# Extra semaphore waits in the hand-ordered tail of the last head group, on the ACT and DVE queues (split of z, causal probabilities)

A Trainium2 kernel in raw Bass, reviewed for correctness before it was run.

## The reference

~~~python
import numpy as np
import jax
import jax.numpy as jnp
def _softmax(x, axis=-1):
    return jax.nn.softmax(x, axis=axis)
def _gelu(x):
    return jax.nn.gelu(x, approximate=True)
def _silu(x):
    return jax.nn.silu(x)
def _sigmoid(x):
    return jax.nn.sigmoid(x)
def _layernorm(x, axis=-1, eps=1e-05):
    m = jnp.mean(x, axis=axis, keepdims=True)
    v = jnp.var(x, axis=axis, keepdims=True)
    return (x - m) / jnp.sqrt(v + eps)
def _scatter_add(tgt, idx, src, axis=0):
    return tgt.at[idx].add(src)
def _segment_sum(src, seg, n):
    return jax.ops.segment_sum(src, seg, n)
kernel_name = 'mk_adaln_d1_jaxref_r8_8339ff'
def setup_inputs(seed: int=0):
    np.random.seed(seed)
    _w = jnp.asarray
    def _L0_attn_setup():
        import jax, jax.numpy as jnp
        import numpy as np
        from jax import lax
        H, KVH, D, CHUNK = (32, 8, 128, 128)
        ROPE_THETA = 10000.0
        RMS_EPS = 1e-05
        def _rope_tables(L):
            inv_freq = 1.0 / ROPE_THETA ** (jnp.arange(0, D, 2, dtype=jnp.float32) / D)
            ang = jnp.arange(L, dtype=jnp.float32)[:, None] * inv_freq
            cos = jnp.concatenate([jnp.cos(ang), jnp.cos(ang)], axis=-1)[:, None, :]
            sin = jnp.concatenate([jnp.sin(ang), jnp.sin(ang)], axis=-1)[:, None, :]
            return (cos, sin)
        def _apply_rope(x, cos, sin):
            half = D // 2
            rot = jnp.concatenate([-x[..., half:], x[..., :half]], axis=-1)
            return x * cos + rot * sin
        key = jax.random.key(seed)
        ks = jax.random.split(key, 10)
        B, L, HID = (1, 512, 512)
        s = lambda fan: 1.0 / np.sqrt(fan)
        return {'hidden_states': jax.random.normal(ks[0], (B, L, HID), jnp.float32), 'Wq': jax.random.normal(ks[1], (H * D, HID), jnp.float32) * s(HID), 'Wk': jax.random.normal(ks[2], (KVH * D, HID), jnp.float32) * s(HID), 'Wv': jax.random.normal(ks[3], (KVH * D, HID), jnp.float32) * s(HID), 'Wo': jax.random.normal(ks[4], (HID, H * D), jnp.float32) * s(H * D), 'Wg': jax.random.normal(ks[5], (H * D, HID), jnp.float32) * (s(HID) * 2 ** (-2.5)), 'Win': jax.random.normal(ks[6], (H, HID), jnp.float32) * s(HID), 'dt_bias': jnp.zeros((H,), jnp.float32), 'A_log_bias': jnp.log(jax.random.uniform(ks[7], (H,), jnp.float32, 1.0, 16.0)), 'gnorm_w': jnp.ones((D,), jnp.float32)}
    _L0_attn_in = _L0_attn_setup()
    def _L0_ffn_setup():
        import jax, jax.numpy as jnp
        import numpy as np
        HIDDEN = 512
        INTER = 1376
        key = jax.random.key(seed)
        k0, k1, k2, k3 = jax.random.split(key, 4)
        scale_h = 1.0 / np.sqrt(HIDDEN)
        scale_i = 1.0 / np.sqrt(INTER)
        return {'x': jax.random.normal(k0, (4, 32, HIDDEN), dtype=jnp.float32), 'w_gate': jax.random.normal(k1, (INTER, HIDDEN), dtype=jnp.float32) * scale_h, 'w_up': jax.random.normal(k2, (INTER, HIDDEN), dtype=jnp.float32) * scale_h, 'w_down': jax.random.normal(k3, (HIDDEN, INTER), dtype=jnp.float32) * scale_i}
    _L0_ffn_in = _L0_ffn_setup()
    _L0_c = _w((lambda *s: np.random.randn(*s).astype(np.float32) * 0.05)(4, 512))
    _L0_wmod = _w((lambda *s: np.random.randn(*s).astype(np.float32) * 0.05)(512, 6 * 512) * 512 ** (-0.5))
    _d = {'L0_attn_hidden_states': _L0_attn_in['hidden_states'], 'L0_attn_Wq': _L0_attn_in['Wq'], 'L0_attn_Wk': _L0_attn_in['Wk'], 'L0_attn_Wv': _L0_attn_in['Wv'], 'L0_attn_Wo': _L0_attn_in['Wo'], 'L0_attn_Wg': _L0_attn_in['Wg'], 'L0_attn_Win': _L0_attn_in['Win'], 'L0_attn_dt_bias': _L0_attn_in['dt_bias'], 'L0_attn_A_log_bias': _L0_attn_in['A_log_bias'], 'L0_attn_gnorm_w': _L0_attn_in['gnorm_w'], 'L0_ffn_w_gate': _L0_ffn_in['w_gate'], 'L0_ffn_w_up': _L0_ffn_in['w_up'], 'L0_ffn_w_down': _L0_ffn_in['w_down'], 'L0_c': _L0_c, 'L0_wmod': _L0_wmod}
    _x0 = _d['L0_attn_hidden_states']
    _d['L0_attn_hidden_states'] = jax.random.normal(jax.random.fold_in(jax.random.key(seed), 1), (4, 256, 512), dtype=_x0.dtype)
    del _x0
    return _d
def reference(L0_attn_hidden_states, L0_attn_Wq, L0_attn_Wk, L0_attn_Wv, L0_attn_Wo, L0_attn_Wg, L0_attn_Win, L0_attn_dt_bias, L0_attn_A_log_bias, L0_attn_gnorm_w, L0_ffn_w_gate, L0_ffn_w_up, L0_ffn_w_down, L0_c, L0_wmod):
    def _L0_attn_ref(hidden_states, Wq, Wk, Wv, Wo, Wg, Win, dt_bias, A_log_bias, gnorm_w):
        import jax, jax.numpy as jnp
        import numpy as np
        from jax import lax
        H, KVH, D, CHUNK = (32, 8, 128, 128)
        ROPE_THETA = 10000.0
        RMS_EPS = 1e-05
        def _rope_tables(L):
            inv_freq = 1.0 / ROPE_THETA ** (jnp.arange(0, D, 2, dtype=jnp.float32) / D)
            ang = jnp.arange(L, dtype=jnp.float32)[:, None] * inv_freq
            cos = jnp.concatenate([jnp.cos(ang), jnp.cos(ang)], axis=-1)[:, None, :]
            sin = jnp.concatenate([jnp.sin(ang), jnp.sin(ang)], axis=-1)[:, None, :]
            return (cos, sin)
        def _apply_rope(x, cos, sin):
            half = D // 2
            rot = jnp.concatenate([-x[..., half:], x[..., :half]], axis=-1)
            return x * cos + rot * sin
        B, L, HID = hidden_states.shape
        NC = L // CHUNK
        q = (hidden_states @ Wq.T).reshape(B, L, H, D)
        k = (hidden_states @ Wk.T).reshape(B, L, KVH, D)
        v = (hidden_states @ Wv.T).reshape(B, L, KVH, D)
        cos, sin = _rope_tables(L)
        q = _apply_rope(q, cos, sin)
        k = _apply_rope(k, cos, sin)
        k = jnp.repeat(k, H // KVH, axis=2)
        v = jnp.repeat(v, H // KVH, axis=2)
        dt = jax.nn.softplus(hidden_states @ Win.T + dt_bias)
        A = -jnp.exp(A_log_bias)
        g = dt * A
        def chunked(t):
            return t.transpose(0, 2, 1, 3).reshape(B, H, NC, CHUNK, D)
        qc, kc = (chunked(q), chunked(k))
        xc = chunked(v * dt[..., None])
        gc = g.transpose(0, 2, 1).reshape(B, H, NC, CHUNK)
        G = jnp.cumsum(gc, axis=-1)
        scores = jnp.einsum('bhnid,bhnjd->bhnij', qc, kc)
        idx = jnp.arange(CHUNK)
        causal = idx[:, None] >= idx[None, :]
        decay = jnp.where(causal, jnp.exp(G[..., :, None] - G[..., None, :]), 0.0)
        y_intra = jnp.einsum('bhnij,bhnjd->bhnid', scores * decay, xc)
        Glast = G[..., -1:]
        k_dec = kc * jnp.exp(Glast - G)[..., None]
        cstates = jnp.einsum('bhnjd,bhnje->bhnde', k_dec, xc)
        chunk_decay = jnp.exp(G[..., -1])
        def step(state, inp):
            dec, cs = inp
            return (state * dec + cs, state)
        init = jnp.zeros((B, H, D, D), hidden_states.dtype)
        _, prev = lax.scan(step, init, (chunk_decay.transpose(2, 0, 1)[..., None, None], cstates.transpose(2, 0, 1, 3, 4)))
        prev = prev.transpose(1, 2, 0, 3, 4)
        y_inter = jnp.einsum('bhnid,bhnde->bhnie', qc * jnp.exp(G)[..., None], prev)
        y = (y_intra + y_inter).reshape(B, H, L, D).transpose(0, 2, 1, 3)
        rms = jnp.sqrt(jnp.mean(jnp.square(y), axis=-1, keepdims=True) + RMS_EPS)
        y = y / rms * gnorm_w
        gate = (hidden_states @ Wg.T).reshape(B, L, H, D)
        y = y * (gate * jax.nn.sigmoid(gate))
        return y.reshape(B, L, H * D) @ Wo.T
    def _L0_ffn_ref(x, w_gate, w_up, w_down):
        import jax, jax.numpy as jnp
        import numpy as np
        HIDDEN = 512
        INTER = 1376
        gate = jax.nn.silu(jnp.einsum('bsh,ih->bsi', x, w_gate))
        up = jnp.einsum('bsh,ih->bsi', x, w_up)
        return jnp.einsum('bsi,hi->bsh', gate * up, w_down)
    x = L0_attn_hidden_states
    mod = (_silu(L0_c) @ L0_wmod).reshape(L0_c.shape[0], 6, 1, -1)
    sa, ca, ga, sb, cb, gb = (mod[:, 0], mod[:, 1], mod[:, 2], mod[:, 3], mod[:, 4], mod[:, 5])
    ga = (2 * (ga >= 0) - 1) * jnp.maximum(jnp.abs(ga), 0.25)
    gb = (2 * (gb >= 0) - 1) * jnp.maximum(jnp.abs(gb), 0.25)
    h = _layernorm(x, axis=-1) * (1 + ca) + sa
    x = x + ga * _L0_attn_ref(h, L0_attn_Wq, L0_attn_Wk, L0_attn_Wv, L0_attn_Wo, L0_attn_Wg, L0_attn_Win, L0_attn_dt_bias, L0_attn_A_log_bias, L0_attn_gnorm_w)
    h = _layernorm(x, axis=-1) * (1 + cb) + sb
    x = x + gb * _L0_ffn_ref(h, L0_ffn_w_gate, L0_ffn_w_up, L0_ffn_w_down)
    return x
_drawn_inputs = setup_inputs
def setup_inputs(seed=0):
    import zlib
    import numpy as np
    out = dict(_drawn_inputs(seed))
    spreads = {'L0_attn_dt_bias': (0.0, 0.1), 'L0_attn_gnorm_w': (1.0, 0.2)}
    factors = {}
    for name, (base, spread) in spreads.items():
        noise = np.random.default_rng([zlib.crc32(name.encode()), seed]).standard_normal(out[name].shape)
        drawn = base * np.exp(spread * noise) if base else spread * noise
        out[name] = jnp.asarray(drawn.astype(out[name].dtype))
    for name, factor in factors.items():
        out[name] = (out[name] * factor).astype(out[name].dtype)
    return out
~~~

## The kernel before

This version failed with a data race:

~~~text
RaceCondition: Single-core race (core 0)
WRITE(z_hi) without proper synchronization with prior op READ(z_hi) which is PE instruction #3606, but this WRITE is only synchronized with PE instructions through #3603.
Prior Instruction I-1615 :  PE Matmult out=[dt.float32@ps_o_set:[[512, 128], [1, 512]]] in=[dt.float32r@wo_lo_set:[[2048, 128], [1, 512]], dt.float32r@z_hi_set:[[512, 128], [1, 128]]] start_tensor_calc=False stop_tensor_calc=False tile_size=(128, 128) tile_position=(0, 0) 
Current Instruction I-3349 : ACT Activation wait:S[z_done]>=62 out=[dt.float32r@z_hi_set:[[512, 128], [1, 512]]] in=[dt.float32@z_set:[[512, 128], [1, 512]], 0, 1, 0] func=ActivationFunctionType.Copy  update:S[zhi_done]++1
~~~

Parts that the change does not touch are left out, as marked.

~~~python
import math
from contextlib import ExitStack
import concourse.bass as bass
from concourse import mybir
ALU = mybir.AluOpType
ACT = mybir.ActivationFunctionType
F32 = mybir.dt.float32
F32R = mybir.dt.float32r
P = 128
B, L, HID = 4, 256, 512
H, KVH, D = 32, 8, 128
CHUNK = 128
INTER = 1376
EPS = 1e-5
GRP = H // KVH
KT = HID // P
NT = B * L // P
CPB = L // CHUNK
IT = -(-INTER // P)
HALF = B * L // 2
assert CHUNK == P and D == P and CPB == 2 and HALF == 512 and GRP == 4 and NT == 8
C_ID, C_COST, C_SINT, C_COS, C_SIN, C_TRI, C_SEL, C_END = 0, 128, 384, 640, 896, 1152, 1280, 1288
LANE = 32
EXP_CAP = 1e18
MASKED = -1e30
POOL_TILES = 7
FIRST_W = 2
W_ORDER = list(range(IT)) + list(range(FIRST_W))
FFN = [(i, it, half) for i, it in enumerate(W_ORDER)
       for half in ((0,) if i < FIRST_W else (1,) if i >= IT else (0, 1))]
LAST_OF = {i: max(e for e, f in enumerate(FFN) if f[0] == i) for i in range(len(W_ORDER))}
EARLY_E = 3
POOL_W = 3
TILE = 4 * HID
LN_SETS = ((0, 2), (2, 2), (4, 2), (6, 1), (7, 1))
POOL_SETS = 2
D_FIRST = 3
SERIES, INNER = (13, 11, 9, 7, 5, 3), 3
CHAIN_ABS = 3
CHAIN_SQUARE = CHAIN_ABS + 4
CHAIN_G = CHAIN_SQUARE + 1 + len(SERIES) + 4
CHAIN_DIFF = CHAIN_G + 1
CHAIN_END = CHAIN_DIFF + 1
GUARD_END = 4
SA, CA, GA, SB, CB, GB = range(6)
MODS = (SA, CA, GA, GB, SB, CB)
# ... lines 47 to 54 left out
def build(nc, x_in, cT_in, wmod_in, wq_in, wg_in, wkv_in, wo_in, win_in, rows_in, gnorm_in,
          wgu_in, wd_in, cst_in, out):
    modrow = nc.dram_tensor("modrow", (2, B * HID), F32, kind="Internal").ap()
    gT_dram = nc.dram_tensor("gT_dram", (H, B * L), F32, kind="Internal").ap()
    with ExitStack() as outer:
        place = {}
        def sb(name, shape, dt=F32, side=None):
            tensor = outer.enter_context(nc.sbuf_tensor(name, shape, dt, side=side))
# ... lines 63 to 78 left out
class Norm:
    def __init__(self, ctx, nc, tag, rows, x1, hT_hi, hT_lo, shift, scale, ident, banks,
                 in_place, hf, rows_given=False):
        def sb(name, shape, dt=F32):
            return ctx.enter_context(nc.sbuf_tensor(name + tag, shape, dt))
        def sem(name):
            return ctx.enter_context(nc.semaphore(name + tag))
# ... lines 86 to 163 left out
def layer(nc, ctx, place, cst, x1, hT_hi, hT_lo, tok, modT, gnorm, ident, modrow, gT_dram,
          x_in, cT_in, wmod_in, wq_in, wg_in, wkv_in, wo_in, win_in, rows_in,
          gnorm_in, cst_in, wgu_in, wd_in, out, norm_rows, raw_pair):
    with ExitStack() as inner:
        def sb(name, shape, dt=F32, side=None):
            tensor = ctx.enter_context(nc.sbuf_tensor(name, shape, dt, side=side))
# ... lines 170 to 173 left out
        def ps(name):
            return ctx.enter_context(nc.psum_tensor(name, [P, HALF], F32))
        def sem(name):
            return ctx.enter_context(nc.semaphore(name))
# ... lines 178 to 206 left out
        pairs = [ctx.enter_context(nc.psum_tensor(n, [P, 2, HALF], F32)) for n in ("ps_q_gt", "ps_kv_x")]
# ... lines 208 to 259 left out
        D_AT_ONCE = len(raw_d) - 4
# ... lines 261 to 292 left out
        ss_ready = sem("ss_ready")
        o_ready = sem("o_ready")
        swap_done = sem("swap_done")
        qsin_done = sem("qsin_done")
# ... lines 297 to 313 left out
        phi_done = sem("phi_done")
        plo_done = sem("plo_done")
        prob_done = sem("prob_done")
        sq_done = sem("sq_done")
# ... lines 318 to 528 left out
        def _(pe):
# ... lines 530 to 572 left out
            def out_product(g, t):
# ... lines 574 to 577 left out
                for h in range(GRP):
                    if h == 2 and t <= 1:
                        pe.wait_ge(wo_late, g + (t + 1))
                    last = three_products(nc.tensor, ps_o[:], z_hi[:, h], z_lo[:, h],
                                          wo_hi[:, h], wo_lo[:, h], h == 0, h == GRP - 1)
                last.then_inc(o_ready, 1)
            def mod_rows(m):
                pe.wait_ge(mod_loaded[m], 16)
# ... lines 586 to 671 left out
            def y_product(g, t):
# ... lines 673 to 681 left out
                nc.tensor.matmul(ps_y[:], v_lo[:, b % 2, c], p_hi, start=False, stop=False)
                pe.wait_ge(plo_done, g * 8 + (t + 1))
                nc.tensor.matmul(ps_y[:], v_hi[:, b % 2, c], p_lo, start=False, stop=True)\
                    .then_inc(y_ready, 1)
# ... lines 686 to 815 left out
        def _(act):
# ... lines 817 to 918 left out
            act.wait_ge(ones_done, 1)
            def squares(g, t):
                act.wait_ge(y_ready, g * 8 + (t + 1))
                nc.scalar.activation(sq_sum[:], ps_y[0:64], ACT.Square)
                nc.scalar.activation(sq_top[:], ps_y[64:128], ACT.Square).then_inc(sq_done, 1)
            def inverse_rms(g, t):
                act.wait_ge(ss_ready, g * 8 + (t + 1))
                nc.scalar.activation(rms[:], ps_ss[:], ACT.Ln, bias=eps_col[:], scale=1.0 / D)\
                    .then_inc(lnss_done, 1)
                act.wait_ge(lnss_done, g * 8 + (t + 1))
                nc.scalar.activation(rms[:], rms[:], ACT.Exp, scale=-0.5).then_inc(rms_done, 1)
            def split_head_hi(g, j):
                act.wait_ge(wh_loaded, g * 128 + 32 * (j + 1))
                nc.scalar.activation(wq_hi[:, j], raw_q[:], ACT.Copy)
                nc.scalar.activation(wg_hi[:, j], raw_g[:], ACT.Copy).then_inc(wh_hi_done, 1)
            def split_kv_hi(g):
                act.wait_ge(kv_loaded, g * 16 + 16)
                nc.scalar.activation(wkv_hi[:], raw_kv[:], ACT.Copy).then_inc(kv_hi_done, 1)
            def split_o_hi(g):
                act.wait_ge(o_ready, g * 8 + 1)
                act.wait_ge(wo_loaded, g * 16 + 16)
                nc.scalar.activation(wo_hi[:, 0:2], raw_o[:, 0:2], ACT.Copy).then_inc(wo_hi_done, 1)
            def split_late_o_hi(g):
                nc.scalar.activation(wo_hi[:, 2:4], raw_o[:, 2:4], ACT.Copy).then_inc(wo_late_hi, 1)
            def split_prob_hi(g, t):
                act.wait_ge(prob_done, g * 8 + (t + 1))
                nc.scalar.activation(prob_hi[:], prob[:], ACT.Copy).then_inc(phi_done, 1)
            def split_z_hi(g, t):
                act.wait_ge(z_done, g * 8 + (t + 1))
                nc.scalar.activation(z_hi[:], z[:], ACT.Copy).then_inc(zhi_done, 1)
            def step(g, t, project, next_batch, next_group):
                b, c = t // 2, t % 2
                swap(g, t)
                squares(g, t)
                if next_group and 1 <= t <= GRP:
                    split_head_hi(g + 1, t - 1)
                if next_group and t == GRP + 1:
                    split_kv_hi(g + 1)
                round_squares(g, t)
                if c == 1:
                    copy_kT(g, b)
                decays(g, t + 1)
                if t == 0:
                    split_o_hi(g)
                exp_gate(g, t)
                if t == 0:
                    split_late_o_hi(g)
                if c == 0:
                    sigmoid(g, t)
                    copy_v(g, b)
                    inverse_rms(g, t)
                    split_prob_hi(g, t + 1)
                    split_z_hi(g, t)
                    exp_g(g, b)
                else:
                    inverse_rms(g, t)
                    split_prob_hi(g, t + 1)
                    split_z_hi(g, t)
                    sigmoid(g, t)
            def squares_whole(g, t):
                act.wait_ge(y_ready, g * 8 + (t + 1))
                act.wait_ge(ss_ready, g * 8 + t)
                nc.scalar.activation(sq_whole[:], ps_y[:], ACT.Square).then_inc(sq_done, 1)
            def split_w_hi(i):
                act.wait_ge(w_loaded[i % 2], 16 * (i // 2 + 1))
                if i >= 2:
                    act.wait_ge(up_ready, LAST_OF[i - 2] + 1)
                nc.scalar.activation(w_hi[:, i % 2], raw_w[i % 2][:], ACT.Copy).then_inc(whi_done, 1)
            def ln_rstd(s):
                first, count = LN_SETS[s]
                span = slice(first, first + count)
                act.wait_ge(var2_done, s + 1)
                nc.scalar.activation(var[:, span], var[:, span], ACT.Ln).then_inc(lnvar2_done, 1)
                act.wait_ge(lnvar2_done, s + 1)
                nc.scalar.activation(rstd[:, span], var[:, span], ACT.Exp, scale=-0.5).then_inc(rstd2_done, 1)
            def ln_modulate(s):
                first, count = LN_SETS[s]
                b = first // CPB
                act.wait_ge(turned2, s + 1)
                if s >= 2:
                    act.wait_ge(lo2_done[0 if s < POOL_SETS + 2 else 1], s - 1 if s < POOL_SETS + 2 else s - 1 - POOL_SETS)
                bank = (pairs[0], pairs[0], pairs[1], ps_s[:].unsqueeze(1), ps_y[:].unsqueeze(1))[s]
                for k in range(KT):
                    last = nc.scalar.activation(
                        hf2[:, s % 2, k, 0:count * P].rearrange("p (c i) -> p c i", c=count),
                        bank[:, 0:count, k * P:(k + 1) * P], ACT.Identity,
                        bias=modT[:, 2, k, b:b + 1], scale=modT[:, 3, k, b:b + 1])
                last.then_inc(hf2_done, 1)
            def ffn_exp(e):
                act.wait_ge(gate_ready, e + 1)
                if e >= 2:
                    act.wait_ge(alo_done, e - 1)
                nc.scalar.activation(prod[e % 2], ps_g, ACT.Exp, scale=-1.0).then_inc(fexp_done, 1)
            def ffn_sigmoid(e):
                act.wait_ge(fcap_done, e + 1)
                nc.scalar.activation(prod[e % 2], prod[e % 2], ACT.Ln, bias=1.0).then_inc(flog_done, 1)
                act.wait_ge(flog_done, e + 1)
                nc.scalar.activation(prod[e % 2], prod[e % 2], ACT.Exp, scale=-1.0).then_inc(fsig_done, 1)
            def ffn_silu(e):
                act.wait_ge(gate_ready, e + 1)
                act.wait_ge(alo_done, e - 1)
                nc.scalar.activation(prod[e % 2], ps_g, ACT.Silu).then_inc(gate_used, 1)
            def ffn_hi(e):
                i, it, half = FFN[e]
                act.wait_ge(prod_done, e + 1)
                nc.scalar.activation(a_hi[it, half][:], prod[e % 2], ACT.Copy).then_inc(ahi_done, 1)
            def split_d_hi(k):
                act.wait_ge(d_loaded[0 if k < D_AT_ONCE else 1 + (k - D_AT_ONCE) // 2],
                            16 * D_AT_ONCE if k < D_AT_ONCE else 32)
                nc.scalar.activation(d_hi[k], raw_d[k][:] if k < D_AT_ONCE else raw_d[k], ACT.Copy)\
                    .then_inc(dhi_done, 1)
            groups(act, step, lambda t: None)
            g = KVH - 1
            split_w_hi(0)
            copy_v(g, 2)
            decays(g, 5)
            squares_whole(g, 4)
            ln_rstd(0)
            split_w_hi(1)
            split_prob_hi(g, 5)
            inverse_rms(g, 4)
            exp_g(g, 2)
            squares_whole(g, 5)
            ln_modulate(0)
            copy_kT(g, 2)
            split_z_hi(g, 4)
            ln_rstd(1)
            decays(g, 6)
            inverse_rms(g, 5)
            decays(g, 7)
            split_prob_hi(g, 6)
            split_z_hi(g, 5)
            ln_modulate(1)
            squares_whole(g, 6)
            split_prob_hi(g, 7)
            inverse_rms(g, 6)
            split_z_hi(g, 6)
            ffn_exp(0)
            squares_whole(g, 7)
            ffn_sigmoid(0)
            ln_rstd(2)
            split_w_hi(2)
            inverse_rms(g, 7)
            ffn_hi(0)
            split_z_hi(g, 7)
            ffn_exp(1)
            ffn_sigmoid(1)
            ln_rstd(3)
            ffn_hi(1)
            ln_modulate(2)
            ln_rstd(4)
            ln_modulate(3)
            ffn_exp(2)
            ln_modulate(4)
            split_w_hi(3)
            ffn_sigmoid(2)
            ffn_hi(2)
            for e in range(EARLY_E, len(FFN)):
                i, it, half = FFN[e]
                ffn_silu(e)
                if e > EARLY_E and e == LAST_OF[i - 1] + 1 and i + 1 < len(W_ORDER):
                    split_w_hi(i + 1)
                ffn_hi(e)
                if e == len(FFN) - 4:
                    for k in range(D_FIRST):
                        split_d_hi(k)
            act.wait_ge(up_ready, len(FFN))
            for k in range(D_FIRST, IT):
                split_d_hi(k)
        @block.vector
        def _(dve):
            def split_head_hi(g, j):
                dve.wait_ge(wh_loaded, g * 128 + 32 * (j + 1))
                split_hi(nc.vector, wq_hi[:, j], raw_q[:])
                split_hi(nc.vector, wg_hi[:, j], raw_g[:]).then_inc(wh_hi_done, 1)
            def split_head_lo_g(g, j):
                dve.wait_ge(wh_hi_done, g * 4 + (j + 1))
                split_lo(nc.vector, wg_lo[:, j], raw_g[:], wg_hi[:, j])
            def split_head_lo_q(g, j):
                split_lo(nc.vector, wq_lo[:, j], raw_q[:], wq_hi[:, j]).then_inc(wh_split, 1)
            def split_head(g, j):
                split_head_hi(g, j)
                split_head_lo_g(g, j)
                split_head_lo_q(g, j)
            def split_kv_hi(g):
                dve.wait_ge(kv_loaded, g * 16 + 16)
                split_hi(nc.vector, wkv_hi[:], raw_kv[:]).then_inc(kv_hi_done, 1)
            def split_kv_lo(g):
                dve.wait_ge(kv_hi_done, g + 1)
                split_lo(nc.vector, wkv_lo[:], raw_kv[:], wkv_hi[:]).then_inc(kv_split, 1)
            def split_o_lo(g):
                dve.wait_ge(wo_hi_done, g + 1)
                split_lo(nc.vector, wo_lo[:, 0:2], raw_o[:, 0:2], wo_hi[:, 0:2]).then_inc(wo_split, 1)
            def copy_scalars(g, b, first=False):
                t0 = (b + 1) % B * CPB
                if first:
                    dve.wait_ge(chain, CHAIN_END)
                nc.vector.tensor_copy(scal[:, t0:t0 + CPB],
                                      tok[:, t0:t0 + CPB, :, group_slice(g, b, GRP)])\
                    .then_inc(scal_done, 1)
            def split_v_lo(g, b):
                bn = (b + 1) % B
                dve.wait_ge(v_done, g * 4 + (b + 2))
                ps_v = ps_kv.rearrange("p (c d) -> p c d", c=CPB)[:, :, D:2 * D]
                split_lo(nc.vector, v_lo[:, bn % 2], ps_v, v_hi[:, bn % 2]).then_inc(vlo_done, 1)
            def rotate_k(g, b, t=0):
                ps_k = ps_kv.rearrange("p (c d) -> p c d", c=CPB)
                dve.wait_ge(v_done, g * 4 + (b + 2))
                if b >= 0:
                    dve.wait_ge(rope_done, g * 8 + min(t + 4, NT))
                nc.vector.tensor_tensor(k_cos, ps_k[:, :, 0:D], cos_k, ALU.mult)
                nc.vector.tensor_tensor(k_sin[:, :, 0:64], ps_k[:, :, 64:128], sin_k[:, :, 0:64],
                                        ALU.mult)
                nc.vector.tensor_tensor(k_sin[:, :, 64:128], ps_k[:, :, 0:64], sin_k[:, :, 64:128],
                                        ALU.mult).then_inc(kparts_done, 1)
                dve.wait_ge(kparts_done, g * 4 + (b + 2))
                nc.vector.tensor_tensor(kr[:], k_cos, k_sin, ALU.add)\
                    .then_inc(kr_done, 1)
            def rotate_q_cos(g, t):
                if t % 2 == 1 or t == -4:
                    dve.wait_ge(kr_done, g * 4 + (max(t, -2) // 2 + 2))
                dve.wait_ge(swap_done, g * 8 + (t + 5))
                nc.vector.tensor_tensor(q_cos[:].rearrange("p (b i) -> p b i", b=2),
                                        ps_q.rearrange("p (b i) -> p b i", b=2), cosT, ALU.mult)\
                    .then_inc(qcos_done, 1)
            def rotate_q_add(g, t):
                half, j = (t // 4 + 1) % 2, t % 4
                dve.wait_ge(qcos_done, g * 8 + (t + 5))
                dve.wait_ge(qsin_done, g * 8 + (t + 5))
                nc.vector.tensor_tensor(qT[:, half, j], q_cos[:], q_sin[:], ALU.add)\
                    .then_inc(rope_done, 1)
            def cap(g, t):
                dve.wait_ge(esig_done, g * 8 + (t + 5))
                nc.vector.tensor_scalar(sig[:], sig[:], EXP_CAP, None, ALU.min).then_inc(cap_done, 1)
            def gate(g, t):
                half, j = (t // 4 + 1) % 2, t % 4
                dve.wait_ge(sig_done, g * 8 + (t + 5))
                nc.vector.scalar_tensor_tensor(sg[:, half, j], ps_g, gnorm[:], sig[:],
                                               ALU.mult, ALU.mult).then_inc(sg_done, 1)
            def add_out(g, t):
                dve.wait_ge(o_ready, g * 8 + (t + 1))
                nc.vector.tensor_tensor(x1[:, (t - 1) % NT], x1[:, (t - 1) % NT], ps_o[:], ALU.add)\
                    .then_inc(sums_done, 1)
            def softplus_before_exp():
                dve.wait_ge(z_ready, 1)
                nc.vector.tensor_tensor(z1, ps_z, rows[:, 0].unsqueeze(1).broadcast_to([P, NT, H]),
                                        ALU.add).then_inc(chain, 1)
                dve.wait_ge(chain, 1)
                nc.vector.tensor_scalar(za, z1, -1.0, None, ALU.mult).then_inc(chain, 1)
                dve.wait_ge(chain, 2)
                nc.vector.tensor_tensor(za, za, z1, ALU.max).then_inc(chain, 1)
            def softplus_argument_of_series():
                dve.wait_ge(exp_done, 1)
                nc.vector.tensor_scalar(zs2, za, 2.0, None, ALU.add).then_inc(chain, 1)
                dve.wait_ge(chain, CHAIN_ABS + 1)
                nc.vector.reciprocal(zs, zs2).then_inc(chain, 1)
                dve.wait_ge(chain, CHAIN_ABS + 2)
                nc.vector.tensor_tensor(zs, zs, za, ALU.mult).then_inc(chain, 1)
                dve.wait_ge(chain, CHAIN_ABS + 3)
                nc.vector.tensor_tensor(zs2, zs, zs, ALU.mult).then_inc(chain, 1)
            def softplus_series(part):
                if part == 0:
                    dve.wait_ge(chain, CHAIN_SQUARE)
                    nc.vector.tensor_scalar(zq, zs2, 1.0 / 15, None, ALU.mult).then_inc(chain, 1)
                    dve.wait_ge(chain, CHAIN_SQUARE + 1)
                for n in range(INNER) if part == 0 else range(INNER, len(SERIES)):
                    odd = SERIES[n]
                    nc.vector.scalar_tensor_tensor(zq, zq, 1.0 / odd, zs2, ALU.add, ALU.mult)\
                        .then_inc(chain, 1)
                    dve.wait_ge(chain, CHAIN_SQUARE + 2 + n)
# ... lines 1189 to 1322 left out
                nc.vector.tensor_tensor(sq_sum[:], sq_sum[:], sq_top[:], ALU.add).then_inc(sqsum_done, 1)
            def gated_y(g, t):
                half = t // 4
                dve.wait_ge(zlo_done, g * 8 + (t + 1))
                dve.wait_ge(sg_done, g * 8 + (4 * half + 4))
                nc.vector.tensor_tensor(z[:], ps_y[:].rearrange("p (h i) -> p h i", h=GRP),
                                        sg[:, half, :, rows_of(t)], ALU.mult).then_inc(zz_done, 1)
                dve.wait_ge(sqhi_done, g * 8 + (t + 1))
                split_lo(nc.vector, sq_parts[64:128], sq_sum[:], sq_parts[0:64]).then_inc(sqlo_done, 1)
            def split_prob_lo(g, t, tail=False):
                if tail:
                    dve.wait_ge(prob_done, g * 8 + (t + 1))
                    split_hi(nc.vector, prob_hi[:], prob[:]).then_inc(phi_done, 1)
                dve.wait_ge(phi_done, g * 8 + (t + 1))
                split_lo(nc.vector, prob_lo[:], prob[:], prob_hi[:]).then_inc(plo_done, 1)
            def normed_z(g, t):
                dve.wait_ge(zz_done, g * 8 + (t + 1))
                dve.wait_ge(rms_done, g * 8 + (t + 1))
                nc.vector.tensor_tensor(z[:], z[:], rms[:].rearrange("p (h i) -> p h i", h=GRP),
                                        ALU.mult).then_inc(z_done, 1)
            def split_z_lo(g, t):
                dve.wait_ge(zhi_done, g * 8 + (t + 2))
                split_lo(nc.vector, z_lo[:], z[:], z_hi[:]).then_inc(zlo_done, 1)
            def step(g, t, project, next_batch, next_group):
                b, c = t // 2, t % 2
                heads, keys = next_group and 1 <= t <= GRP, next_group and t == GRP + 1
                gate(g, t - 1)
                if c == 1:
                    split_v_lo(g, b)
                    rotate_k(g, b, t)
                rotate_q_cos(g, t)
                if c == 0:
                    cross_probabilities(g, t)
                sum_squares(g, t)
                rotate_q_add(g, t)
                gated_y(g, t)
                add_out(g, t)
                if heads:
                    split_head_lo_g(g + 1, t - 1)
                    split_head_lo_q(g + 1, t - 1)
                if keys:
                    split_kv_lo(g + 1)
                if c == 0:
                    copy_scalars(g, b)
                if t == 0:
                    split_o_lo(g)
                if c == 0:
                    cap(g, t)
                probabilities(g, t + 1)
                if c == 1:
                    cap(g, t)
                normed_z(g, t)
                split_prob_lo(g, t + 1)
                split_z_lo(g, t)
            def gate_y(g, t):
                dve.wait_ge(sq_done, g * 8 + (t + 1))
                dve.wait_ge(zlo_done, g * 8 + (t + 1))
                dve.wait_ge(sg_done, g * 8 + 8)
                nc.vector.tensor_tensor(z[:], ps_y[:].rearrange("p (h i) -> p h i", h=GRP),
                                        sg[:, 1, :, rows_of(t)], ALU.mult).then_inc(zz_done, 1)
            def ln_stats(t):
                if t < POOL_TILES:
                    dve.wait_ge(residual[0], t + 1)
                else:
                    dve.wait_ge(residual[1], t - POOL_TILES + 1)
                nc.vector.bn_stats(stats[:, t], x1[:, t]).then_inc(stats2_done, 1)
                dve.wait_ge(stats2_done, t + 1)
                nc.vector.bn_aggr(mv[:, t], stats[:, t]).then_inc(mv2_done, 1)
            def ln_variance(s):
                first, count = LN_SETS[s]
                span = slice(first, first + count)
                dve.wait_ge(mv2_done, first + count)
                nc.vector.tensor_scalar(var[:, span], mv[:, span, 1], EPS, None, ALU.add).then_inc(var2_done, 1)
            def ln_normalise(s):
                first, count = LN_SETS[s]
                dve.wait_ge(rstd2_done, s + 1)
                if s >= 2:
                    dve.wait_ge(turned2, s - 1)
                for t in range(first, first + count):
                    nc.vector.tensor_scalar(xn2[:, t % 4], x1[:, t], mv[:, t, 0:1], rstd[:, t:t + 1],
                                            ALU.subtract, ALU.mult).then_inc(xn2_done, 1)
            def ln_cut(s):
                first, count = LN_SETS[s]
                return slice(first * P, (first + count) * P), hf2[:, s % 2, :, 0:count * P]
            def ln_hi(s):
                at, full = ln_cut(s)
                dve.wait_ge(hf2_done, s + 1)
                if s >= 2:
                    dve.wait_ge(kv_ready, KVH * B)
                split_hi(nc.vector, hT_hi[:, :, at], full).then_inc(hi2_done, 1)
            def ln_lo(s):
                at, full = ln_cut(s)
                dve.wait_ge(hi2_done, s + 1)
                split_lo(nc.vector, hT_lo[:, :, at], full, hT_hi[:, :, at]).then_inc(lo2_done[1], 1)
            def split_w_lo(i):
                dve.wait_ge(whi_done, i + 1)
                split_lo(nc.vector, w_lo[:, i % 2], raw_w[i % 2][:], w_hi[:, i % 2]).then_inc(wlo_done[1], 1)
            def ffn_cap(e):
                dve.wait_ge(fexp_done, e + 1)
                nc.vector.tensor_scalar(prod[e % 2], prod[e % 2], EXP_CAP, None, ALU.min)\
                    .then_inc(fcap_done, 1)
            def ffn_gated(e):
                dve.wait_ge(fsig_done, e + 1)
                nc.vector.tensor_tensor(prod[e % 2], ps_g, prod[e % 2], ALU.mult).then_inc(gate_used, 1)
            def ffn_prod(e):
                dve.wait_ge(gate_used, e + 1)
                dve.wait_ge(up_ready, e + 1)
                nc.vector.tensor_tensor(prod[e % 2], ps_q, prod[e % 2], ALU.mult).then_inc(prod_done, 1)
            def ffn_lo(e):
                i, it, half = FFN[e]
                dve.wait_ge(ahi_done, e + 1)
                split_lo(nc.vector, a_lo[it, half][:], prod[e % 2], a_hi[it, half][:]).then_inc(alo_done, 1)
            def split_d_lo(k):
                dve.wait_ge(dhi_done, k + 1)
                split_lo(nc.vector, d_lo[k], raw_d[k][:] if k < D_AT_ONCE else raw_d[k], d_hi[k])\
                    .then_inc(dlo_done, 1)
            probabilities(0, 0)
            split_prob_lo(0, 0, True)
            groups(dve, step, lambda t: None)
            g = KVH - 1
            ln_stats(0)
            gate(g, 3)
            ln_stats(1)
            gate_y(g, 4)
            ln_variance(0)
            probabilities(g, 5)
            add_out(g, 4)
            cross_probabilities(g, 4)
            split_prob_lo(g, 5)
            ln_normalise(0)
            split_v_lo(g, 2)
            rotate_k(g, 2, 4)
            ln_stats(2)
            normed_z(g, 4)
            copy_scalars(g, 2)
            ln_stats(3)
            ln_hi(0)
            ln_variance(1)
            split_z_lo(g, 4)
            ln_normalise(1)
            gate_y(g, 5)
            probabilities(g, 6)
            normed_z(g, 5)
            add_out(g, 5)
            split_prob_lo(g, 6)
            split_z_lo(g, 5)
            probabilities(g, 7)
            ln_hi(1)
            gate_y(g, 6)
            cross_probabilities(g, 6)
            add_out(g, 6)
            split_prob_lo(g, 7)
            ln_stats(4)
            normed_z(g, 6)
            ln_stats(5)
            ln_variance(2)
            split_z_lo(g, 6)
            ffn_cap(0)
            gate_y(g, 7)
            ffn_gated(0)
            ln_normalise(2)
            ffn_prod(0)
            normed_z(g, 7)
            ffn_lo(0)
            add_out(g, 7)
            split_z_lo(g, 7)
            ffn_cap(1)
            ln_stats(6)
            ln_variance(3)
            ffn_gated(1)
            add_out(g, 8)
            dve.wait_ge(sums_done, KVH * NT + 1)
            dve.wait_ge(ga_loaded, 16)
            scale_sum(nc.vector, 1, NT - 1)
            add_x(nc.vector, dve, 1, NT - 1, 0)
            ffn_prod(1)
            ln_normalise(3)
            ln_stats(7)
            ln_variance(4)
            ffn_lo(1)
            ln_hi(2)
            ln_normalise(4)
            ln_lo(2)
            ln_hi(3)
            ln_lo(3)
            ffn_cap(2)
            ln_hi(4)
            ln_lo(4)
            ffn_gated(2)
            split_w_lo(3)
            ffn_prod(2)
            ffn_lo(2)
            for e in range(EARLY_E, len(FFN)):
                i, it, half = FFN[e]
                ffn_prod(e)
                if e > EARLY_E and e == LAST_OF[i - 1] + 1 and i + 1 < len(W_ORDER):
                    split_w_lo(i + 1)
                ffn_lo(e)
                if e == len(FFN) - 4:
                    for k in range(D_FIRST):
                        split_d_lo(k)
            for k in range(D_FIRST, IT):
                split_d_lo(k)
            dve.wait_ge(gb_loaded, 16)
            for t in range(NT):
                dve.wait_ge(down_ready, t + 1)
                if t >= 2:
                    dve.wait_ge(out_stored[t % 2], 16 * (t // 2))
                nc.vector.tensor_tensor(res[t % 2][:], down_bank(t), grow[:, t // CPB], ALU.mult)\
                    .then_inc(res_scaled, 1)
                dve.wait_ge(res_scaled, t + 1)
                nc.vector.tensor_tensor(res[t % 2][:], res[t % 2][:], x1[:, t], ALU.add).then_inc(res_done, 1)
        @block.gpsimd
        def _(pool):
            def mask(g, b):
                cells = dec[:, (b + 1) % 2].rearrange("p h c i -> p (h c) i")
                pool.wait_ge(expg_done, g * 4 + (b + 2))
                nc.gpsimd.tensor_tensor(cells, cells,
                                        future[:].unsqueeze(1).broadcast_to([P, GRP * CPB, CHUNK]),
                                        ALU.add).then_inc(mask_done, 1)
            def split_late_o(g):
                pool.wait_ge(wo_late_hi, g + 1)
                split_lo(nc.gpsimd, wo_lo[:, 2:4], raw_o[:, 2:4], wo_hi[:, 2:4]).then_inc(wo_late, 1)
            def rotate_q_sin(g, t):
                pool.wait_ge(swap_done, g * 8 + (t + 5))
                q2 = q_sin[:].rearrange("p (b i) -> p b i", b=2)
                nc.gpsimd.tensor_tensor(q2, q2, sinT, ALU.mult).then_inc(qsin_done, 1)
            nc.gpsimd.memset(silu_c, 0.0).then_inc(silu_zero, 1)
            nc.gpsimd.memset(eps_col[:], EPS)
            nc.gpsimd.memset(future[:], 0.0).then_inc(future_done, 1)
            nc.gpsimd.memset(ones[:].bitcast(F32), 1.0).then_inc(ones_done, 1)
            nc.gpsimd.memset(wo_hi[:].bitcast(F32), 0.0)
            nc.gpsimd.memset(wo_lo[:, 0:2].bitcast(F32), 0.0).then_inc(wo_split, 1)
            nc.gpsimd.memset(wo_lo[:, 2:4].bitcast(F32), 0.0).then_inc(wo_late, 1)
            nc.gpsimd.memset(z_hi[:].bitcast(F32), 0.0).then_inc(zhi_done, 1)
            nc.gpsimd.memset(z_lo[:].bitcast(F32), 0.0).then_inc(zlo_done, 1)
            pool.wait_ge(future_done, 1)
            nc.gpsimd.affine_select(out=future[:], in_=future[:], compare_op=ALU.is_ge, fill=MASKED,
                                    base=0, pattern=[[1, CHUNK]], channel_multiplier=-1)\
                .then_inc(future_done, 1)
            for t in range(NT):
                norm.pool_split_lo(pool, t)
            pool.wait_ge(tables_loaded, 16)
            for t in range(-4, 0):
                rotate_q_sin(0, t)
                if t == -2:
                    pool.wait_ge(rows_ready, KT * len(MODS))
                    nc.gpsimd.memset(x1[:], 0.0).then_inc(zeros_done, 1)
            def step(g, t, project, next_batch, next_group):
                b, c = t // 2, t % 2
                if project:
                    rotate_q_sin(g, t)
                if t == 0:
                    split_late_o(g)
                if c == 0 and next_batch:
                    mask(g, b)
            def residual_tile(t):
                pool.wait_ge(sums_done, KVH * NT - (NT - 1) + t + 1)
                pool.wait_ge(ga_loaded, 16)
                scale_sum(nc.gpsimd, 0, t)
                add_x(nc.gpsimd, pool, 0, t, t)
            def split_w_lo(i):
                pool.wait_ge(whi_done, i + 1)
                split_lo(nc.gpsimd, w_lo[:, i % 2], raw_w[i % 2][:], w_hi[:, i % 2]).then_inc(wlo_done[0], 1)
            def ln_lo(s):
                first, count = LN_SETS[s]
                at, full = slice(first * P, (first + count) * P), hf2[:, s % 2, :, 0:count * P]
                pool.wait_ge(hi2_done, s + 1)
                split_lo(nc.gpsimd, hT_lo[:, :, at], full, hT_hi[:, :, at]).then_inc(lo2_done[0], 1)
            def between(t):
                if t in (2, 3):
                    residual_tile(t - 2)
# ... lines 1595 to 1606 left out
def constants():
# ... lines 1608 to 1610 left out
    cst[:, C_SEL:C_SEL + B] = np.tile(np.eye(LANE)[:, 0:B], (P // LANE, 1))
# ... lines 1612 to 1621 left out
def kernel(L0_attn_hidden_states, L0_attn_Wq, L0_attn_Wk, L0_attn_Wv, L0_attn_Wo, L0_attn_Wg,
# ... lines 1623 to 1653 left out
    args = {name: nc.dram_tensor(name, a.shape, F32, kind="ExternalInput").ap()
            for name, a in arrays.items()}
    out = nc.dram_tensor("out", (NT, P, HID), F32, kind="ExternalOutput").ap()
# ... lines 1657 to 1660 left out
~~~

## The change

The last four tiles of group 7 run in a hand-written order that interleaves attention with the second layer norm and the first FFN tiles, so the ordering that `step` gave implicitly has to be stated. On ACT, each overwrite of `z_hi` first waits until the output product that reads the previous `z_hi` has signalled `o_ready`. On DVE, each new `probabilities` call first waits until the low-part split of the previous `prob` has signalled `plo_done`. No arithmetic, buffer or instruction order is changed.

~~~diff
--- before.py
+++ after.py
@@ -1040,27 +1040,31 @@
             exp_g(g, 2)
             squares_whole(g, 5)
             ln_modulate(0)
             copy_kT(g, 2)
+            act.wait_ge(o_ready, g * 8 + 5)
             split_z_hi(g, 4)
             ln_rstd(1)
             decays(g, 6)
             inverse_rms(g, 5)
             decays(g, 7)
             split_prob_hi(g, 6)
+            act.wait_ge(o_ready, g * 8 + 6)
             split_z_hi(g, 5)
             ln_modulate(1)
             squares_whole(g, 6)
             split_prob_hi(g, 7)
             inverse_rms(g, 6)
+            act.wait_ge(o_ready, g * 8 + 7)
             split_z_hi(g, 6)
             ffn_exp(0)
             squares_whole(g, 7)
             ffn_sigmoid(0)
             ln_rstd(2)
             split_w_hi(2)
             inverse_rms(g, 7)
             ffn_hi(0)
+            act.wait_ge(o_ready, g * 8 + 8)
             split_z_hi(g, 7)
             ffn_exp(1)
             ffn_sigmoid(1)
             ln_rstd(3)
@@ -1444,8 +1448,9 @@
             gate(g, 3)
             ln_stats(1)
             gate_y(g, 4)
             ln_variance(0)
+            dve.wait_ge(plo_done, g * 8 + 5)
             probabilities(g, 5)
             add_out(g, 4)
             cross_probabilities(g, 4)
             split_prob_lo(g, 5)
@@ -1460,13 +1465,15 @@
             ln_variance(1)
             split_z_lo(g, 4)
             ln_normalise(1)
             gate_y(g, 5)
+            dve.wait_ge(plo_done, g * 8 + 6)
             probabilities(g, 6)
             normed_z(g, 5)
             add_out(g, 5)
             split_prob_lo(g, 6)
             split_z_lo(g, 5)
+            dve.wait_ge(plo_done, g * 8 + 7)
             probabilities(g, 7)
             ln_hi(1)
             gate_y(g, 6)
             cross_probabilities(g, 6)
~~~

## The check

The check is the build for the chip, then a run in the instruction-level simulator with its race detector on. The run must end, and the outputs must be finite and agree with the reference within bounds. The ways it can end:

A. it passes
B. a data race: two accesses to the same memory (SBUF, PSUM or DRAM) that nothing orders, a PSUM bank conflict among them
C. a semaphore race: a wait that different increments can meet, or an increment or clear that is not ordered with a wait and can change what the wait sees
D. deadlock or hang: instructions wait on each other for ever, whether the build finds the cycle, the simulator stops, or the run times out
E. NaN or inf turns up in an output or on the way
F. wrong values: finite, but they differ from the reference by more than the check allows
G. a read of memory that was never written or still holds another tile's data, or an access out of bounds
H. the build refuses the kernel: no space, an operand or instruction that the hardware rules do not allow, or a check of the builder such as low-precision accumulation
I. the chip stops the program with an error

## The review, before the run

**z_hi (ACT writes, PE and DVE read).** The memset gives `zhi_done` = 1, and `split_z_lo(g,t)` waits `zhi_done >= g*8+t+2`. `add_out(g,t)` waits `o_ready >= g*8+t+1` and adds into `x1[:, (t-1) % NT]`. So `out_product(g,t)` consumes the z of tile t-1 and must finish before `split_z_hi(g,t)`.

The needed values for g = 7, t = 4..7 are 61, 62, 63 and 64. The four new waits (`g * 8 + 5` to `g * 8 + 8`) are exactly these.

The old failure fits this reading. DVE runs `add_out(g, 4)` and `add_out(g, 6)` before the matching `normed_z`, so z_done 61 and 63 already imply the product. For t = 5 and t = 7 `normed_z` comes first, so z_done 62 and 64 imply nothing about PE. The report was at z_done >= 62; t = 7 had the same hole, and it is closed too.

**z_lo.** `split_z_lo` waits on `zhi_done`, which now follows `o_ready`. DVE's own `add_out(g,t)` also precedes it in every case.

**Deadlock from the ACT waits.**
- t = 4 and t = 6: the condition was already implied, so nothing new can block.
- t = 5: the old report shows PE already inside `out_product(7,5)` when this write ran. The shown body waits between heads only for `t <= 1`, so the product finishes without later ACT work. Its `zlo_done` 62 comes from `split_z_lo(g, 4)`, earlier on DVE.
- t = 7: `out_product(7,7)` needs the z of tile 6, split earlier on both engines. Later ACT work (`ffn_exp(1)`, `ffn_sigmoid(1)`, `ln_rstd(3)`) reaches PE through DVE instructions that sit behind `add_out(g, 7)`, which waits for the same 64. Gate and up product 1 need `ffn_gated(0)` and `ffn_prod(0)`, both earlier. No cycle found.

**prob (DVE writes; ACT and DVE read).** `split_prob_lo(g,t)` raises `plo_done` to g*8+t+1. The waits 61, 62, 63 precede `probabilities` 5, 6, 7 and need splits 4, 5, 6. Split 4 is issued in `step(7,3)`, and splits 5 and 6 stand above their waits in the DVE queue, so none waits on a later instruction. `split_prob_lo` also waits `phi_done`, which covers ACT's read of prob. `probabilities(g, 7)` is the only one ahead of the `gate_y` that would imply its wait.

**prob_hi, prob_lo.** `split_prob_hi` 5, 6, 7 follow `squares_whole` 4, 5, 6, each of which waits the y product that read the old value. `split_prob_lo` 5, 6, 7 follow `gate_y` 4, 5, 6, which wait `sq_done`. Safe.

**z, rms, sq_whole, ps_ss.** `gate_y` waits `zlo_done`. Each `inverse_rms(t)` follows `split_z_hi(t-1)`, so `normed_z` has read rms. `squares_whole` waits the previous `ss_ready`, and ACT reads ps_ss before issuing the next `squares_whole`. Safe.

**Early FFN and layer norm.** `prod` reuse waits `alo_done`. `w_hi[:, 0]` reuse waits `up_ready >= 1`. `hf2` reuse waits `lo2_done` 1 and 2 from pool, then 1 from DVE. `xn2` slots 0 to 3 are reused behind `turned2` 1, 2, 3. Safe as far as shown.

**Semaphores.** In the shown code `o_ready` is raised only by PE and `plo_done` only by DVE. New waiters add no ambiguous increment.

**Numerics, shapes, space.** Unchanged.

**Least trust.** The earlier run stopped at `split_z_hi(7,5)`, so the rest of the tail has no run behind it. The hidden PE tail and the bodies of `probabilities` and `cross_probabilities` matter most, because `probabilities(g, 7)` now precedes `gate_y(g, 6)`. The b = 2 pair already ran `probabilities(5)` before `cross_probabilities(4)` without a report, which is good evidence for the b = 3 pair.

Chances: A 0.69, B 0.18, C 0.02, D 0.04, E 0.01, F 0.04, G 0.01, H 0.005, I 0.005.

Forecast: A.

## The result

The version passed the check. It also gave the right result on a Trainium2 chip.

## Why

**What the earlier run fixes.** The old report names an ACT write of `z_hi` under `S[z_done]>=62`. `split_z_hi(g, t)` waits `z_done >= g * 8 + (t + 1)`, so 62 is g = 7, t = 5. The reader that it is not ordered against is a PE matmul into `ps_o` with `wo_lo` and `z_hi`, which belongs to an output product. `z_hi` held tile 4 then. `add_out(g, t)` waits `o_ready >= g * 8 + (t + 1)` and adds to `x1[:, (t - 1) % NT]`, so the product on tile 4 is `out_product(7, 5)` and completes as `o_ready` = 62.

**Why the loop did not need the wait.** In DVE's `step`, `add_out(g, t)` stands above `normed_z(g, t)`. The DVE queue passes `o_ready >= g * 8 + (t + 1)` before it can raise `z_done` to that value, so ACT's wait on `z_done` carried the PE read with it. The tail keeps that order for tiles 4 and 6. It puts `normed_z(g, 5)` above `add_out(g, 5)` and `normed_z(g, 7)` above `add_out(g, 7)`, so for those tiles `z_done` no longer carries the product through `add_out`.

**What orders it now.** `act.wait_ge(o_ready, g * 8 + 6)` asks for 62 directly before `split_z_hi(g, 5)`. The increment sits on the last matmul of the product (`last.then_inc(o_ready, 1)`), so all earlier reads of `z_hi` in that product are behind it. The other three waits ask for 61, 63 and 64. The 61 and 63 are already implied through `add_out`. Whether 64 was implied is not settled. On DVE, `ffn_prod(0)`, which waits `up_ready >= 1`, stands above `normed_z(g, 7)`, so `z_done` 64 follows that product. Before `split_z_hi(g, 7)`, ACT also runs `ffn_hi(0)`, whose `prod_done` follows the same `up_ready`. The PE order of that product against `out_product(7, 7)` is in lines left out.

**The slips that would have broken it.** One less at t = 5 (61) is met by `out_product(7, 4)`, and the reported race stays. One more (63) asks for the product that reads the very tile this write produces. `split_z_hi(g, 5)` would stand before `out_product(7, 6)` in the data order and wait for it, so a cycle would be expected. Both are reasoned, not run.

**prob.** DVE reads `prob` in `split_prob_lo` and rewrites it in the next `probabilities`. In the tail, `gate_y(g, 4)` waits `sq_done`, which follows `y_ready`, and `y_product` waits `plo_done` on PE before raising it. So 61 is implied before `probabilities(g, 5)`, and `gate_y(g, 5)` gives 62 before `probabilities(g, 6)`. Only `probabilities(g, 7)` stands above its covering `gate_y(g, 6)`, so, as far as the printed lines show, `dve.wait_ge(plo_done, g * 8 + 7)` is the one that adds order through a semaphore; the body of `probabilities` is left out. `split_prob_lo(g, 6)`, which raises 63, is above it in the same queue, so the wait cannot block itself. No run shows a failure on `prob` without these waits.

**No cycle from the t = 5 wait.** `split_z_lo(g, 5)` on DVE needs the delayed `split_z_hi(g, 5)`, but `add_out(g, 5)` above it already waits for the same 62. The passing run shows that no cycle exists in the left-out PE tail either.

**Not settled.** The change came as one set of seven waits, so the pass does not say which were needed beyond the one at t = 5.

## On a chip

The Trainium skill's "ScalarE: Activation LUTs" page says that the chip's own `Exp` and `Ln` results are spline fits, with `exp` measured at up to 165 ULP off. Here the chip run was also right. Nothing shown says how many chip runs were made, or whether a chip run of the earlier version would have gone wrong.

## The review in hindsight

The forecast was right. The step that decided it was the count: "The needed values for g = 7, t = 4..7 are 61, 62, 63 and 64. The four new waits (`g * 8 + 5` to `g * 8 + 8`) are exactly these." It used the one-tile offset in `add_out` to find which product reads which z, and tied the reported 62 to t = 5. The comparison of `add_out` against `normed_z` order then explained why tiles 4 and 6 were already covered. It also saw that only `probabilities(g, 7)` ran ahead of the `gate_y` that would imply its wait.

Two sentences claim too much: "so z_done 62 and 64 imply nothing about PE" and "t = 7 had the same hole, and it is closed too." Both values follow `gate_y`, whose `sq_done` follows PE's `y_ready`. For t = 7 only the order of `add_out` and `normed_z` was checked: DVE also runs `ffn_prod(0)`, which waits `up_ready >= 1`, above `normed_z(g, 7)`, and ACT passes `ffn_hi(0)` before that write. That could already have covered the product, depending on the PE order, so the hole at t = 7 is possible rather than shown.

## What to carry to other kernels

When a loop body is unrolled into a hand-ordered tail, list the orderings that the loop gave only through the position of another instruction, here `add_out` above `normed_z`, and check each one again in the new order. Where one is lost, wait before the overwrite on the completion semaphore of each reader that is no longer ordered before it. Work out the wait value with numbers, using the offset between the tile written and the product that reads it. Check too that the increment awaited does not depend on the instruction being held, or on anything behind it in the same queue.
